# A change to a kernel

A Trainium2 kernel in raw Bass. Each change is traced through the code before it is run; then its result is given, and at the end why.

## The inputs

From the reference program:

~~~python
kernel_name = 'mk_seq_preln_d2_jaxref_r8_53b847'
~~~

The reference program's inputs, by name, type and shape:

~~~text
L0_attn_x: float32 [4, 1024, 128]
L0_attn_W_kv: float32 [128, 32]
L0_attn_g_kv: float32 [32]
L0_attn_W_kdec: float32 [32, 128]
L0_attn_W_vdec: float32 [32, 128]
L0_attn_W_q: float32 [128, 64]
L0_attn_W_qdec: float32 [64, 128]
L0_attn_W_krope: float32 [128, 512]
L0_attn_W_qrope: float32 [64, 512]
L0_attn_W_o: float32 [128, 128]
L0_ffn_router_w: float32 [128, 8]
L0_ffn_router_b: float32 [8]
L0_ffn_w1: float32 [8, 128, 1024]
L0_ffn_w2: float32 [8, 512, 128]
L1_attn_Wqkv: float32 [384, 128]
L1_attn_bqkv: float32 [384]
L1_attn_Wout: float32 [128, 128]
L1_attn_bout: float32 [128]
L1_attn_Wgate: float32 [128, 128]
L1_attn_bgate: float32 [128]
L1_attn_pos_bias: float32 [38, 16]
L1_ffn_ln_gamma: float32 [128]
L1_ffn_ln_beta: float32 [128]
L1_ffn_abel_w: float32 [128, 128]
L1_ffn_abel_b: float32 [128]
L1_ffn_moe_gate_w: float32 [128, 8]
L1_ffn_moe_gate_b: float32 [8]
L1_ffn_ew1: float32 [8, 128, 256]
L1_ffn_eb1: float32 [8, 256]
L1_ffn_ew2: float32 [8, 256, 128]
L1_ffn_eb2: float32 [8, 128]
L1_ffn_gens: float32 [3, 128, 128]
L1_ffn_gc_w: float32 [256, 1]
L1_ffn_gc_b: float32 [1]
~~~

## The kernel

This version passes the check below. Parts that the changes do not touch are left out, as marked.

~~~python
import numpy as np
import concourse.bass as bass
from concourse import mybir
from collections import namedtuple
from contextlib import ExitStack
F32 = mybir.dt.float32
F32R = mybir.dt.float32r
BF16 = mybir.dt.bfloat16
U32 = mybir.dt.uint32
ALU = mybir.AluOpType
ACT = mybir.ActivationFunctionType
AX = mybir.AxisListType
B, T, D = 4, 1024, 128
NT = B * T // 128
# ... lines 15 to 20 left out
NE = NT + 7
class Lane:
    def __init__(self, eng, own):
        self.eng, self.own, self.n, self.met, self.stage = eng, own, 0, {}, 0
    def wait_ge(self, sem, n):
        n += sem.base
        if n > self.met.get(sem.h.name, 0):
            self.met[sem.h.name] = n
            self.eng.wait_ge(sem.h, n)
    def then(self, ins):
        self.n += 1
        ins.then_inc(self.own.h, 1)
        self.wait_ge(self.own, self.n)
# ... lines 34 to 38 left out
    def add(self, kind, *at, ring=None):
        n = self.count[kind] = self.count.get(kind, 0) + 1
        slot = before = None
        if ring:
            log, size = self.log[ring], self.slots[ring]
            slot, before = len(log) % size, log[-size] if len(log) >= size else None
            log.append((kind, n))
        w = Work(kind, n, at, slot, before)
        self.items.append(w)
        return w
def run_beside(main, side, late, ratio):
    k = -float(late)
    alive = True
    for _ in main:
        k += 1.0
        while alive and k >= ratio:
            k -= ratio
            try:
                next(side)
            except StopIteration:
                alive = False
    for _ in side:
        pass
def all_of(*parts):
    for part in parts:
        for _ in part:
            pass
class Program:
# ... lines 67 to 70 left out
        self.S = [ctx.enter_context(nc.psum_tensor(f"S{i}", [128, 1024], F32)) for i in range(3)]
# ... lines 72 to 82 left out
    def sem(self, name):
        if name not in self.sems:
            self.sems[name] = Signal(self.ctx.enter_context(self.nc.semaphore(name)), 0)
        return self.sems[name]
# ... lines 87 to 96 left out
    def sb(self, st, name, shape, dt=F32):
        return st.enter_context(self.nc.sbuf_tensor(name, shape, dt))
# ... lines 99 to 115 left out
def free_half(p, lane, w, h):
    if w.before:
        kind, n = w.before
        lane.wait_ge(p.done(kind), 2 * n - 1 + h if kind in BY_HALF else n)
def free_slot(p, lane, w):
    if w.before:
        free_half(p, lane, w, 1)
# ... lines 123 to 126 left out
CAP, RW0 = B * T + 128, 132
class Route0:
    loads = ("rw", "iota", "rb", "tri", "one", "base", "first", "idn")
    def __init__(self, p, st):
        def sb(name, shape, dt=F32):
            return p.sb(st, name, shape, dt)
        self.xs = p.nc.dram_tensor("xs", (8 * CAP + 128, RW0), F32, kind="Internal").ap()
        self.small = {n: sb(n + "0", [128, w]) for n, w in
# ... lines 135 to 137 left out
        self.tri, self.one = sb("tri16", [128, 128], BF16), sb("one16", [128, 128], BF16)
# ... lines 139 to 146 left out
    def pieces(self, o, b, h):
        o.add("ln1", b, h)
        yield
        self.n[b, h] = o.add("ln2", b, h).n
# ... lines 151 to 167 left out
def route0_tensor(p, r, pe, te, w):
    s, S, m, q = w.slot, p.S, r.small, room0(w)
# ... lines 170 to 197 left out
def route0_vector(p, r, dve, ve, w):
    S, s, m, q = p.S, w.slot, r.small, room0(w)
# ... lines 200 to 227 left out
            ve.tensor_copy(r.one[:], m["one"][:])
# ... lines 229 to 240 left out
def route0_gpsimd(p, r, pool, ge, w):
    if w.kind == "send0":
# ... lines 243 to 246 left out
        ge.indirect_dma_start(r.xs, bass.IndirectOffsetOnAxis(r.posu[q][:, i:i + 1], 0), r.xr[q][:, i, :], None).then_inc(p.sem("d_sc0").h, 16)
# ... lines 248 to 251 left out
NEXT = {(3, 0): ("ln1",), (3, 2): ("ln2",), (3, 5): ("ln3",), (3, 6): ("ln4",), (3, 8): ("xnT",), (3, 10): ("kv",),
# ... lines 253 to 255 left out
    for later, kind in enumerate(("rope", "spin", "high", "low")):
        at = 8 + 4 * n + later
# ... lines 258 to 260 left out
class Attn0:
    names = ("wkd", "wvd", "wo0")
    def __init__(self, p, st, route):
        self.route = route
# ... lines 265 to 284 left out
        self.at, self.aT = sb("at", [128, 8, 128]), sb("aT", [128, 512])
# ... lines 286 to 289 left out
    def order(self, o):
# ... lines 291 to 298 left out
        pieces = [(qt, part) for qt in range(7, -1, -1) for part in range(qt // 4 + 1)]
        def flush():
            two = (pend.pop(0), pend.pop(0))
            u, qh, kb = two[1].at[:3]
            o.add("pv", u, qh, two)
# ... lines 304 to 315 left out
        def attend(u):
            for qh in range(2):
                for kb in range(4 * qh + 4):
# ... lines 319 to 321 left out
                    if tails and next(tails[0], 0) == 0:
                        tails.pop(0)
                    yield
        def beside(u, step):
            b, n = u // 8 + 1, u // 4 + 1
            for h in range(2):
                if u >= 8 and (u % 8, step) in ROUTES[h]:
                    next(routes[b - 2, h])
# ... lines 330 to 341 left out
        first("fuse", "ln1", "ln2", "ln3", "ln4", "xnT", ("rope", "cq", 0), ("spin", "cq", 0), ("high", "cq", 0), "kv", ("rope", "cq", 1),
# ... lines 343 to 347 left out
        for u in range(NU):
            for step, _ in enumerate(attend(u)):
# ... lines 350 to 357 left out
def shipped(p, lane, u):
    lane.wait_ge(p.sem(f"d_q{u % 4}"), 256 * (u // 4 + 1))
# ... lines 360 to 364 left out
def attn0_sync(p, k, sp, ye):
# ... lines 366 to 372 left out
    for n in k.route.loads:
        ye.dma_start(k.route.small[n][:], a[n]).then_inc(p.sem("d_r0").h, 16)
    for u in range(NU):
        b, group = u // 8, u // 4
        if u >= 4:
            sp.wait_ge(p.made("st"), 24 * (u - 3))
        for name, tiles, high in (("cq", k.Q, 0), ("ck", k.K, 1)):
            dst = tiles[u % 4]
            if group:
                sp.wait_ge(p.sem("g_rope_l"), 4 * group - (2 if name == "cq" else 0))
            else:
                sp.wait_ge(p.sem("v_rope_l"), 2 if name == "cq" else 4)
            sp.wait_ge(p.done(name), b + 1)
            for h in range(2):
                r, q = 16 * (2 * u % 8 + h), 8 * (2 * u % 16 + h)
                rope, content = k.RH[name][r:r + 16].bitcast(F32), k.CH[name][q:q + 8].bitcast(F32)
                for at, many, src in ((64, 2, rope[:, high]), (96, 1, content[:, high:high + 1]), (104, 2, content),
                                      (0, 4, rope.rearrange("p a b t -> p (a b) t"))):
                    rows = dst[at:at + many * src.shape[0], h, :].bitcast(F32)
                    ye.dma_start(rows, src).then_inc(p.sem(f"d_q{u % 4}").h, 16)
CONSTS0, WEIGHTS0 = 16 * 4, 16 * 8
def attn0_tensor(p, k, pe, te):
    S, A, W = p.S, p.A, k.W
    for w in k.items:
        s = w.slot
        if w.kind not in BY_HALF:
            free_slot(p, pe, w)
        if w.kind in ("rT", "rl", "rk"):
# ... lines 401 to 403 left out
            pe.wait_ge(p.sem("v_xn"), w.n)
# ... lines 405 to 417 left out
        elif w.kind in ("cq", "ck"):
# ... lines 419 to 446 left out
        elif w.kind == "mx":
            u, qt, part = w.at
            Q, K, n = k.Q[u % 4], k.K[u % 4], min(512, 128 * (qt + 1) - 512 * part)
            pe.wait_ge(p.sem("g_ones"), 1)
            shipped(p, pe, u)
            for h in range(2):
                free_half(p, pe, w, h)
                te.matmul(S[s][:, 512 * h:512 * h + n], Q[0:120, h, 128 * qt:128 * qt + 128],
                          K[0:120, h, 512 * part:512 * part + n], start=True, stop=True).then_inc(p.made("mx").h, 1)
# ... lines 456 to 466 left out
        elif w.kind == "pv":
            u, qh, two = w.at
# ... lines 469 to 473 left out
            pe.wait_ge(p.done("st"), 2 * two[1].n)
            if diagonal(two[1]):
                pe.wait_ge(p.sem("g_causal"), diagonal(two[1]))
            for e in two:
# ... lines 478 to 500 left out
    S, a = p.S, p.a
# ... lines 502 to 507 left out
        if w.kind in ("rT", "rhot"):
# ... lines 509 to 537 left out
        elif w.kind in ("cq", "ck"):
# ... lines 539 to 570 left out
def attn0_vector(p, k, dve, ve):
    S, x = p.S, p.x
# ... lines 573 to 578 left out
    for w in k.items:
        s = w.slot
        if w.kind in ("rn", "rl", "rhot", "rpos"):
            route0_vector(p, k.route, dve, ve, w)
        elif w.kind == "ln1" and len(w.at) == 2:
# ... lines 584 to 587 left out
        elif w.kind == "ln1":
# ... lines 589 to 591 left out
        elif w.kind == "ln2":
            k.ln[w.at] = w.n
            ln_mean(p, dve, ve, 4 if len(w.at) == 2 else 8)
        elif w.kind == "ln3":
# ... lines 596 to 603 left out
            ln_apply(p, ve, k.xn, x[:, 8 * b:8 * b + 8, :], range(4, 8)).then_inc(p.sem("v_xn").h, 1)
# ... lines 605 to 618 left out
        elif w.kind in ("cq", "ck"):
# ... lines 620 to 655 left out
        elif w.kind == "mx":
            u, qt, part = w.at
            if u:
                dve.wait_ge(p.made("mxT"), u)
            n = 128 * (qt + 1) - 512 * part
            for h in range(2):
                dve.wait_ge(p.made("mx"), 2 * w.n - 1 + h)
                if part == 0 and qt >= 4:
# ... lines 664 to 700 left out
def attn0_gpsimd(p, k, pool, ge):
# ... lines 702 to 709 left out
    for w in k.items:
        if w.kind == "ln2":
# ... lines 712 to 720 left out
            name, i = w.at[2:]
            c, high = slice(512 * i, 512 * i + 512), 0 if name == "cq" else 1
            pool.wait_ge(p.sem("a_rope"), w.n)
            ge.tensor_tensor(k.RH[name][:, 1 - high, :, c], k.tA[:], k.RH[name][:, high, :, c].bitcast(F32), ALU.subtract).then_inc(p.sem("g_rope_l").h, 1)
        elif w.kind == "mxT":
            u = w.at[0]
            pool.wait_ge(p.done("mxT"), w.n)
            ge.dma_start(k.Q[u % 4][120:121, :, :].rearrange("p h (n d) -> p (h n) d", d=128).bitcast(F32),
                         k.mT[:].bitcast(F32)[:, None, :]).then_inc(p.sem(f"d_m{u % 2}").h, 16)
        elif w.kind == "st" and diagonal(w):
            u, qh, kb, c = w.at
            P, start = k.P[(w.n - 1) % NP0], 0 if kb < 2 else c
            wide = c + 128 - start
            pool.wait_ge(p.done("st"), 2 * w.n)
            pool.wait_ge(p.sem("g_P1"), 1)
            ge.affine_select(P[:, :, start:c + 128], P[:, :, start:c + 128], [[0, 2], [1, wide]], ALU.is_ge, 0.0,
                             base=start - c, channel_multiplier=-1).then_inc(p.sem("g_causal").h, 1)
def barrier(p, lane, eng):
    lane.stage += 1
    if lane.own:
        eng.drain().then_inc(p.sem("stage").h, 1)
    lane.wait_ge(p.sem("stage"), 4 * lane.stage)
# ... lines 743 to 749 stand in the diff
            return p.sb(st, name, shape, dt)
        self.wt = {n: sb(n, [128, 128]) for n in ("uq", "uk", "uv", "uw", "ug", "uo", "bo")}
        self.bias, self.ms, self.bq = sb("bias1", [128, 4]), sb("ms", [128, 5]), sb("bq", [128, 5])
        self.near, self.far = sb("near", [128, 2, 1024]), sb("far", [128, 3, 80])
        self.blk = sb("blk", [128, 16])
        self.yg = sb("yg", [128, 8, 128])
class Ffn0:
    def __init__(self, p, st, route):
        def sb(name, shape, dt=F32):
            return p.sb(st, name, shape, dt)
        self.route = route
        self.ys = p.nc.dram_tensor("ys", (B * T, 128), F32, kind="Internal").ap()
        route.more_room(p, st)
        self.w1, self.w2 = sb("w1", [128, 8 * 1024]), sb("w2", [128, 8 * 512])
        self.small = {n: sb(n + "0", [128, w]) for n, w in (("thr", 256), ("upto", 64), ("tix", 7 * NE), ("t128", NE), ("pads", RW0))}
        self.gm, self.G, self.GT = (sb(n, [128, 3, 128]) for n in ("gm", "G", "GT"))
        self.F = [sb(f"F{i}", [128, 3, 128]) for i in range(2)]
        self.FT = [sb(f"FT{i}", [128, 3, 128]) for i in range(2)]
        self.cnt, self.nt, self.cs, self.jump = (sb(n, [128, 8]) for n in ("cnt0", "nt", "cs", "jump0"))
        self.more, self.upn = sb("more", [128, 256]), sb("upn", [128, 64])
        self.past, self.hop = sb("past", [128, 7 * NE]), sb("hop0", [128, 7 * NE])
        self.et, self.row, self.over, self.gone = (sb(n, [128, NE]) for n in ("et", "row0", "over0", "gone0"))
        self.eti, self.rowi, self.endi = sb("eti", [128, NE], U32), sb("rowi0", [128, NE], U32), sb("endi0", [128, 8], U32)
        self.xg = [sb(f"xg{i}", [128, RW0]) for i in range(NX)]
        self.id = [sb(f"id0{i}", [128, 1], U32) for i in range(4)]
        self.xgT = [sb(f"xgT{i}", [128, 128]) for i in range(NH)]
        self.th, self.uu, self.hT = ([sb(f"{n}{i}", [128, 512]) for i in range(2)] for n in ("th", "uu", "hT"))
        self.hh = [sb(f"hh{i}", [128, 512]) for i in range(NH)]
        self.yo = [sb(f"yo{i}", [128, 128]) for i in range(4)]
        self.items = self.order(p.order)
    def order(self, o):
        start = len(o.items)
        def exponentials():
            o.add("gT", ring="S")
            for d in range(DEG - 1, 0, -1):
                o.add("ex", d, ring="S")
                yield
            o.add("fT", ring="S")
            for n in range(SQ):
                o.add("sq", n, ring="S")
                yield
            o.add("R", ring="S")
# ... lines 792 to 804 stand in the diff
                o.add("turn", t, ring="A")
            if 0 <= t - 1 < NE:
                o.add("up", t - 1, ring="S")
            if 0 <= t - DA < NE:
                o.add("across", t - DA, ring="S")
            if t >= DD:
                o.add("down", t - DD, ring="A")
            if t % 2:
# ... lines 813 to 818 stand in the diff
        ye.dma_start(k.small[n][:], a[n][:, 0:k.small[n].shape[1]]).then_inc(p.sem("d_f0").h, 16)
    ye.dma_start(k.gm[:], a["gm"]).then_inc(p.sem("d_gm").h, 16)
    for e in range(4):
        ye.dma_start(k.w1[:, 2048 * e:2048 * e + 2048], a["w1"][:, 2 * e:2 * e + 2, :].rearrange("p e n -> p (e n)")).then_inc(p.sem("d_w0").h, 16)
        ye.dma_start(k.w2[:, 1024 * e:1024 * e + 1024], a["w2"][:, 2 * e:2 * e + 2, :, :].rearrange("p e j n -> p (e j n)")).then_inc(p.sem("d_w0").h, 16)
    for n in one.wt:
        ye.dma_start(one.wt[n][:], a[n]).then_inc(p.sem("d_a1").h, 16)
    for t, n in ((one.bias, "bias1"), (one.ms, "ms"), (one.near, "near"), (one.far, "far"), (one.blk, "blk")):
        ye.dma_start(t[:], a[n]).then_inc(p.sem("d_a1").h, 16)
# ... lines 828 to 837 stand in the diff
    for t in range(NE):
        if t >= NX:
            sp.wait_ge(p.made("turn"), t - NX + 1)
# ... lines 841 to 846 stand in the diff
    expert = {}
    for w in k.items:
        s = w.slot
        free_slot(p, pe, w)
        if w.kind in ("rT", "rl", "rk"):
            route0_tensor(p, k.route, pe, te, w)
        elif w.kind == "gT":
            pe.wait_ge(p.sem("v_G"), 1)
            turn_over(te, p, S[s], k.G, 3).then_inc(p.made("gT").h, 1)
        elif w.kind == "ex":
            pe.wait_ge(p.done("gT"), 1)
            pe.wait_ge(p.sem("v_F"), w.n)
            for i in range(3):
                ins = te.matmul(S[s][:, 128 * i:128 * i + 128], k.GT[:, i, :], k.F[0][:, i, :], start=True, stop=True)
            ins.then_inc(p.made("ex").h, 1)
        elif w.kind == "fT":
            pe.wait_ge(p.done("ex"), DEG - 1)
            turn_over(te, p, S[s], k.F[0], 3).then_inc(p.made("fT").h, 1)
        elif w.kind == "sq":
            f, ft = k.F[w.at[0] % 2], k.FT[w.at[0] % 2]
            pe.wait_ge(p.done("fT"), 1)
            if w.n > 1:
                pe.wait_ge(p.done("sq"), w.n - 1)
# ... lines 870 to 883 left out
        elif w.kind == "up":
            t = w.at[0]
            pe.wait_ge(p.sem("d_w0"), 16 * 8)
            pe.wait_ge(p.done("turn"), w.n)
            pe.wait_ge(p.sem("v_row0"), 1)
            expert[t] = te.value_load(k.eti[0:1, t:t + 1], min_val=0, max_val=7)
            for c in (0, 512):
                ins = te.matmul(S[s][:, c:c + 512], k.xgT[t % NH][:], k.w1[:, bass.ds(expert[t] * 1024 + c, 512)], start=True, stop=True)
            ins.then_inc(p.made("up").h, 1)
        elif w.kind == "across":
            t = w.at[0]
            pe.wait_ge(p.done("up"), w.n)
            for j in range(4):
                ins = te.transpose(S[s][:, 128 * j:128 * j + 128], k.hh[t % NH][:, 128 * j:128 * j + 128], p.ident[:])
            ins.then_inc(p.made("across").h, 1)
        elif w.kind == "down":
            t = w.at[0]
            pe.wait_ge(p.done("across"), w.n)
            for j in range(4):
                ins = te.matmul(A[s][:, 0:128], k.hT[t % 2][:, 128 * j:128 * j + 128], k.w2[:, bass.ds(expert[t] * 512 + 128 * j, 128)],
                                start=(j == 0), stop=(j == 3))
            ins.then_inc(p.made("down").h, 1)
def ffn0_scalar(p, k, act, se):
    S, A = p.S, p.A
    for w in k.items:
# ... lines 909 to 914 stand in the diff
                act.wait_ge(p.made("up"), w.n - NH)
            se.activation(k.xgT[(w.n - 1) % NH][:], A[s][:, 0:128], ACT.Copy).then_inc(p.done("turn").h, 1)
        elif w.kind == "up":
            act.wait_ge(p.made("up"), w.n)
            if w.n > 2:
                act.wait_ge(p.done("up"), w.n - 2)
            se.activation(k.th[(w.n - 1) % 2][:], S[s][:, 0:512], ACT.Tanh, scale=0.5).then_inc(p.sem("a_tanh").h, 1)
        elif w.kind == "across":
            act.wait_ge(p.made("across"), w.n)
            if w.n > 2:
                act.wait_ge(p.made("down"), w.n - 2)
            se.activation(k.hT[(w.n - 1) % 2][:], S[s][:, 0:512], ACT.Copy).then_inc(p.done("across").h, 1)
def flat(t):
    return t[:].rearrange("p n d -> p (n d)")
def expert_tiles(dve, ve, k, base, first, tix, ne):
    sm = k.small
    by_e = lambda t: t[:].rearrange("p (e k) -> p e k", e=8)
    by_t = lambda t: t[:].rearrange("p (t e) -> p t e", e=7)
    dve.then(ve.tensor_tensor(k.cnt[:], base[:], first[:], ALU.subtract))
    dve.then(ve.tensor_tensor(by_e(k.more), k.cnt[:, :, None].broadcast_to([128, 8, 32]), by_e(sm["thr"]), ALU.is_gt))
    dve.then(ve.tensor_reduce(k.nt[:], by_e(k.more), AX.X, ALU.add))
    ve.tensor_scalar(k.jump[:], k.nt[:], -128.0, float(CAP), ALU.mult, ALU.add)
    dve.then(ve.tensor_tensor(by_e(k.upn), k.nt[:, None, :].broadcast_to([128, 8, 8]), by_e(sm["upto"]), ALU.mult))
# ... lines 938 to 944 left out
    dve.then(ve.scalar_tensor_tensor(k.over[:], k.row[:], -8.0 * CAP, k.gone[:], ALU.add, ALU.mult))
# ... lines 946 to 948 left out
def ffn0_vector(p, k, one, dve, ve):
    S, A, x = p.S, p.A, p.x
    for w in k.items:
        s = w.slot
        if w.kind in ("rn", "rl", "rhot", "rpos"):
            route0_vector(p, k.route, dve, ve, w)
        elif w.kind == "ln1":
# ... lines 956 to 959 left out
        elif w.kind == "ln2":
# ... lines 961 to 963 left out
        elif w.kind == "tiles0":
            dve.wait_ge(p.sem("d_f0"), 16 * len(k.small))
            base = k.route.small["base"]
            dve.wait_ge(p.done("rk"), 2 * B)
            ve.tensor_copy(k.endi[:], base[:]).then_inc(p.sem("v_end0").h, 1)
            expert_tiles(dve, ve, k, base, k.route.small["first"], "tix", NE).then_inc(p.sem("v_row0").h, 1)
# ... lines 970 to 1015 left out
        elif w.kind == "down":
            t = w.at[0]
            dve.wait_ge(p.made("down"), w.n)
            if t >= 4:
                dve.wait_ge(p.sem(f"d_ys{t % 4}"), 16 * (t // 4))
# ... lines 1021 to 1023 left out
def ffn0_gpsimd(p, k, one, pool, ge):
    for w in k.items:
        if w.kind == "ln2":
# ... lines 1027 to 1031 left out
    for t in range(NE):
        pool.wait_ge(p.sem(f"d_xg{t % NX}"), 16 * (t // NX + 1))
        if t > 3:
            pool.wait_ge(p.sem(f"d_ys{t % 4}"), 16 * (t // 4))
# ... lines 1036 to 1038 left out
        ge.indirect_dma_start(k.ys, bass.IndirectOffsetOnAxis(k.id[t % 4][:, 0:1], 0), k.yo[t % 4][:], None,
                              bounds_check=B * T - 1, oob_is_err=False).then_inc(p.sem(f"d_ys{t % 4}").h, 16)
    for i in range(4):
        pool.wait_ge(p.sem(f"d_ys{i}"), 16 * len(range(i, NE, 4)))
RW, G, NC1, NQ1 = 144, 4, 8, 3
class Route1:
    loads = ("mw", "mb", "base", "first", "idt", "cols")
    def __init__(self, p, st, first):
        def sb(name, shape, dt=F32):
            return p.sb(st, name, shape, dt)
        def two(name, shape, dt=F32):
            return [sb(f"{name}{i}", shape, dt) for i in range(2)]
        self.xq = p.nc.dram_tensor("xq", (8 * CAP + 128, RW), F32, kind="Internal").ap()
        self.small = {n: sb(n + "1", [128, w]) for n, w in (("mw", 8), ("mb", 8), ("base", 8), ("first", 8), ("cols", 3))}
        self.small["idt"] = sb("idt", [128, 32, 2])
        self.small["iota"], self.tri, self.one = first.small["iota"], first.tri, first.one
        self.n1, self.nT = two("n1", [128, G, 128]), sb("nT", [128, NC1, 128 * G])
        self.n2 = [two(f"n2{q}", [128, G, RW]) for q in range(NQ1)]
# ... lines 1057 to 1064 left out
    def add(self, o, kind, *at, ring=None, banks=None):
        if (kind, *at) not in self.placed:
            self.placed.add((kind, *at))
            w = o.add(kind, *at, ring=ring)
            if ring:
                self.bank[kind, at[0]] = banks[w.slot]
def route1_tensor(p, r, pe, te, w):
    m, c = r.small, w.at[0]
# ... lines 1073 to 1091 left out
def route1_scalar(p, r, act, se, w):
# ... lines 1093 to 1096 left out
    elif w.kind == "nT":
        act.wait_ge(p.made("nT"), c + 1)
        act.wait_ge(p.sem("d_r1"), 16 * len(r.loads))
        se.activation(r.nT[:, c, :], r.bank["nT", c][:, 0:128 * G], ACT.Identity, bias=r.small["cols"][:, 2:3],
                      scale=r.small["cols"][:, 1:2]).then_inc(p.done("nT").h, 1)
# ... lines 1102 to 1112 left out
def route1_vector(p, r, dve, ve, w):
    m, c = r.small, w.at[0]
# ... lines 1115 to 1167 left out
def route1_gpsimd(p, r, pool, ge, w):
    c = w.at[0]
    if w.kind in ("p1", "p2"):
# ... lines 1171 to 1173 left out
    elif w.kind == "send":
# ... lines 1175 to 1179 left out
        ge.indirect_dma_start(r.xq, bass.IndirectOffsetOnAxis(r.posu[q][:, h, i:i + 1], 0), r.n2[q][h][:, i, :], None).then_inc(p.sem(f"d_xq{q}").h, 16)
# ... lines 1181 to 1183 left out
NCH = 2 * B
PLACES = {(0, 0): (("xo", -3), ("vw", 0, 0), ("bo", 1)), (0, 2): (("xT1", 1),),
          (1, 0): (("k1", 1, 0), ("gate", 0)), (1, 2): (("vw", 0, 1),),
          (2, 0): (("k1", 1, 1),), (2, 1): (("qg", 1),), (2, 2): (("aT1", -2), ("ln1", 2), ("ln2", 2)),
          (3, 0): (("rstd", 2), ("ga", -2), ("gg", 1), ("qm", 1, 0)), (3, 1): (("vt", 1),), (3, 2): (("qm", 1, 1), ("wo1", -2), ("ln3", 2))}
# ... lines 1189 to 1191 left out
class Attn1:
    def __init__(self, p, st, route):
        self.route = route
        def sb(name, shape, dt=F32):
            return p.sb(st, name, shape, dt)
        def two(name, shape):
            return [sb(f"{name}{i}", shape) for i in range(2)]
        self.xn, self.xT = sb("xn1", [128, 4, 128]), sb("xT1", [128, WAY + T])
        self.kT, self.Qm, self.q = two("kT", [128, WAY + 512]), two("Qm", [128, 4, 512]), two("qf", [128, 512])
        self.gT, self.vt = [sb(f"gT{i}", [128, 512]) for i in range(3)], sb("vt", [128, 10, 128])
        self.Vo, self.VB = two("Vo", [128, 5, 4, 128]), two("VB", [128, 16, 8, 18])
        self.prod, self.sc, self.mx = two("prod", [128, 5, 128]), two("sc", [128, 16, 69]), two("mx1", [128, 16])
        self.pr, self.pt = [sb(f"pr{i}", [128, 1024]) for i in range(3)], two("pt", [128, 1024])
# ... lines 1205 to 1207 left out
        self.at, self.ga = two("at1", [128, 4, 128]), sb("ga", [128, 512])
        self.items = self.order(p.order, p.X)
    def order(self, o, X):
        start = len(o.items)
        slotted = ("vw", "aT1", "xT1", "wo1", "k1", "qg", "gg", "vt")
        self.slot = {}
        self.n = {}
        def piece(name, *at):
            w = o.add(name, *at, ring="X" if name in slotted else None)
            self.slot[name, at[0]], self.n[name, at[0]] = w.slot, w.n
        steps = {}
        for name, later, spot in STEPS1:
            steps.setdefault((later, spot), []).append((name, ()))
        for n, (later, spot) in enumerate(SENDS1):
            steps.setdefault((later, spot), []).append(("send", (n // 4, n % 4)))
        def routing(t, spot):
            for late in range(2, -1, -1):
                c = t // 4 - 3 - late
                if 0 <= c < NCH:
                    for name, more in steps.get((t % 4 + 4 * late, spot), ()):
                        self.route.add(o, name, c, *more, ring="X" if name in R1PE else None, banks=X)
        def place(c, i, spot):
            for name, later, *half in PLACES.get((i, spot), ()):
# ... lines 1231 to 1239 stand in the diff
        for t in range(NT + 4):
            c, i = t // 4, t % 4
            if 0 <= t - 3 < NT:
                o.add("lt", t - 3)
            if t + 1 < NT:
                o.add("pd", t + 1)
            if t >= 4:
                self.slot["av", t - 4] = o.add("av", t - 4, ring="V").slot
            if 0 <= t - 3 < NT:
                o.add("pt", t - 3, ring="P")
            if 0 <= t - 1 < NT:
                o.add("fix", t - 1)
            if t < NT:
                o.add("sc", t, ring="C")
                o.add("lo", t, ring="L")
            if 0 <= t - 1 < NT:
                o.add("exp", t - 1)
            place(c, i, 0)
            if t >= 4:
                o.add("out", t - 4)
            place(c, i, 1)
            if c + 2 < NCH and i < 2:
                o.add("add", 4 * (c + 2) + 2 * i)
                o.add("add", 4 * (c + 2) + 2 * i + 1)
            place(c, i, 2)
        for name, c in (("xo", NCH - 2), ("aT1", NCH - 1), ("ga", NCH - 1), ("wo1", NCH - 1), ("xo", NCH - 1)):
            piece(name, c)
        return o.items[start:]
# ... lines 1268 to 1285 stand in the diff
        for n, o in enumerate(FAR):
            a, w = o % 128, 2 + 4 * (c % 2) - o // 128
            ye.dma_start(k.Vo[c % 2][a:128, n, :, :], k.vt[0:128 - a, w:w + 4, :]).then_inc(p.sem(f"d_vo{c % 2}").h, 16)
            if a:
                ye.dma_start(k.Vo[c % 2][0:a, n, :, :], k.vt[128 - a:128, w - 1:w + 3, :]).then_inc(p.sem(f"d_vo{c % 2}").h, 16)
    for n in two.loads:
        ye.dma_start(two.small[n][:], p.a[n]).then_inc(p.sem("d_f1").h, 16)
def attn1_tensor(p, k, one, pe, te):
    C, P, X, L, V = p.C, p.P, p.X, p.L, p.V
    pe.wait_ge(p.sem("d_a1"), LOADS1)
    for w in k.items:
        s = w.slot
        free_slot(p, pe, w)
        if w.kind in R1PE:
            route1_tensor(p, k.route, pe, te, w)
        elif w.kind == "xT1":
            pe.wait_ge(p.sem("v_xn"), B + w.n)
            turn_over(te, p, X[s], k.xn, 4).then_inc(p.made("xT1").h, 1)
        elif w.kind == "k1":
            at = 512 * (w.at[0] % 2) + 352 * w.at[1]
            pe.wait_ge(p.done("xT1"), w.at[0] + 1)
            pe.wait_ge(p.sem("v_pads"), 1)
            te.matmul(X[s][:, 0:352], one.wt["uk"][:], k.xT[:, at:at + 352], start=True, stop=True).then_inc(p.made("k1").h, 1)
# ... lines 1309 to 1326 left out
        elif w.kind == "sc":
            t = w.at[0]
            c, i = t // 4, t % 4
            pe.wait_ge(p.done("k1"), 2 * c + 2)
            pe.wait_ge(p.sem("a_qm"), 2 * c + 2)
            for turn in range(2):
                for j in range(4):
                    for g in (turn, 2 + turn):
                        rows, h = slice(32 * g, 32 * g + 32), 4 * g + j
                        for q in range(4):
                            at = WAY - 32 + 128 * i + 32 * q
                            ins = te.matmul(C[32 * q:32 * q + 32, 64 * h:64 * h + 64], k.Qm[c % 2][rows, j, 128 * i + 32 * q:128 * i + 32 * q + 32],
                                            k.kT[c % 2][rows, at:at + 64], start=True, stop=True, tile_position=(32 * g, 32 * q))
# ... lines 1340 to 1356 left out
        elif w.kind == "av":
# ... lines 1358 to 1361 left out
            for pair in range(8):
                for q in range(4):
                    ins = te.matmul(V[32 * q:32 * q + 32, 18 * pair:18 * pair + 18], k.pt[t % 2][:, 128 * pair + 32 * q:128 * pair + 32 * q + 32],
                                    k.VB[c % 2][:, 4 * i + q, pair, :], start=True, stop=True, tile_position=(0, 32 * q))
# ... lines 1366 to 1376 left out
def attn1_scalar(p, k, one, act, se):
    P, X = p.P, p.X
    for w in k.items:
        s = w.slot
        if w.kind in R1ACT:
            route1_scalar(p, k.route, act, se, w)
        elif w.kind == "xT1":
            c = w.at[0]
            act.wait_ge(p.made("xT1"), w.n)
# ... lines 1386 to 1388 left out
            se.activation(k.xT[:, at:at + 512], X[s], ACT.Copy).then_inc(p.done("xT1").h, 1)
        elif w.kind == "k1":
            c, half = w.at
            act.wait_ge(p.made("k1"), w.n)
# ... lines 1393 to 1396 left out
            se.activation(k.kT[c % 2][:, 352 * half:352 * half + 352], X[s][:, 0:352], ACT.Identity, bias=one.bias[:, 3:4]).then_inc(p.done("k1").h, 1)
        elif w.kind == "qg":
            c = w.at[0]
            act.wait_ge(p.made("qg"), w.n)
            act.wait_ge(p.sem("g_ones1"), 1)
# ... lines 1402 to 1404 left out
        elif w.kind == "qm":
            c = w.at[0]
            act.wait_ge(p.done("qg"), c + 1)
            if c > 1:
                act.wait_ge(p.made("sc"), 4 * (c - 1))
            for j in range(2 * w.at[1], 2 * w.at[1] + 2):
                ins = se.activation(k.Qm[c % 2][:, j, :], k.q[c % 2][:], ACT.Identity, scale=one.ms[:, j:j + 1])
            ins.then_inc(p.sem("a_qm").h, 1)
        elif w.kind == "gg":
            c = w.at[0]
            act.wait_ge(p.made("gg"), w.n)
            act.wait_ge(p.sem("g_ones1"), 1)
            if c > 2:
                act.wait_ge(p.done("aT1"), c - 2)
            se.activation(k.gT[c % 3][:], X[s], ACT.Tanh, bias=one.bias[:, 0:1], scale=0.5).then_inc(p.done("gg").h, 1)
        elif w.kind == "vt":
            c = w.at[0]
            at = 2 + 4 * (c % 2)
            act.wait_ge(p.made("vt"), w.n)
            if c:
                act.wait_ge(p.sem(f"d_vo{(c - 1) % 2}"), VO_LOADS * ((c - 1) // 2 + 1))
            se.activation(k.vt[:, at:at + 4, :], X[s].rearrange("p (n d) -> p n d", d=128), ACT.Copy).then_inc(p.done("vt").h, 1)
# ... lines 1427 to 1433 stand in the diff
                rows = slice(64 * e, 64 * e + 64)
                ins = se.activation(k.VB[c % 2][rows, 8 * half:8 * half + 8, :, 9 * e:9 * e + 8], X[s][rows, :].rearrange("p (n h d) -> p n h d", n=8, h=8), ACT.Copy)
            ins.then_inc(p.done("vw").h, 1)
        elif w.kind == "exp":
            t = w.at[0]
            act.wait_ge(p.sem("v_sub"), w.n)
            if t > 2:
                act.wait_ge(p.made("pt"), t - 2)
            se.activation(k.pr[t % 3][:].rearrange("p (h n) -> p h n", h=16), k.sc[t % 2][:, :, 0:64], ACT.Exp).then_inc(p.sem("a_near").h, 1)
            if t > 4:
                act.wait_ge(p.sem("g_lt"), t - 4)
                act.wait_ge(p.sem("v_far"), t - 4)
            se.activation(k.pl[t % 5][:], k.sc[t % 2][:, :, 64:69], ACT.Exp).then_inc(p.sem("a_far").h, 1)
        elif w.kind == "pt":
            t = w.at[0]
            act.wait_ge(p.made("pt"), w.n)
            if t > 1:
                act.wait_ge(p.made("av"), t - 1)
            se.activation(k.pt[t % 2][:], P[:], ACT.Copy).then_inc(p.done("pt").h, 1)
def attn1_vector(p, k, one, f0, dve, ve):
    C, X, L, V, x = p.C, p.X, p.L, p.V, p.x
    share = f0.route.share
# ... lines 1456 to 1461 left out
    for w in k.items:
        s = w.slot
        if w.kind in R1DVE:
            route1_vector(p, k.route, dve, ve, w)
        elif w.kind == "add":
            n = w.at[0]
            dve.wait_ge(p.sem("v_share"), 1)
            dve.wait_ge(p.sem(f"d_yg{n // 4 % 2}"), 16 * (n // 8 + 1))
            ve.scalar_tensor_tensor(x[:, n, :], one.yg[:, n % 8, :], share[:, n:n + 1], x[:, n, :], ALU.mult, ALU.add).then_inc(p.sem("v_add").h, 1)
        elif w.kind == "ln1":
# ... lines 1472 to 1474 left out
        elif w.kind == "ln2":
            ln_mean(p, dve, ve, 4)
        elif w.kind == "ln3":
            c = w.at[0]
            dve.wait_ge(p.sem("v_mean"), k.n["ln2", c])
            dve.wait_ge(p.sem("g_rstd"), k.n["ln2", c])
            if c:
                dve.wait_ge(p.made("xT1"), c)
            ln_apply(p, ve, k.xn, x[:, 4 * c:4 * c + 4, :], range(4)).then_inc(p.sem("v_xn").h, 1)
# ... lines 1484 to 1509 left out
            dve.then(ve.tensor_tensor(k.den[:], k.den[:], o[:, :, 8], ALU.add))
            ve.reciprocal(k.rec[:], k.den[:]).then_inc(p.sem("v_far").h, 1)
            dve.wait_ge(p.sem("g_lt"), w.n)
            num = k.num[:].rearrange("p (h d) -> p h d", d=8)
            dve.then(ve.tensor_tensor(num, k.lg[t % 3][:].rearrange("p (h d) -> p h d", d=8), o[:, :, 0:8], ALU.add))
            dve.wait_ge(p.sem("v_far"), w.n)
            if c > 1:
                dve.wait_ge(p.made("aT1"), c - 1)
            ve.tensor_tensor(k.at[c % 2][:, i, :].rearrange("p (h d) -> p h d", d=8), num,
                             k.rec[:, :, None].broadcast_to([128, 16, 8]), ALU.mult).then_inc(p.done("av").h, 1)
        elif w.kind == "ga":
            c = w.at[0]
            s = k.slot["aT1", c]
            dve.wait_ge(p.made("aT1"), w.n)
            dve.wait_ge(p.sem("v_gate"), c + 1)
            if w.n > 1:
                dve.wait_ge(p.made("wo1"), w.n - 1)
            ve.scalar_tensor_tensor(k.ga[:], X[s], one.bias[:, 1:2], k.gT[c % 3][:], ALU.add, ALU.mult).then_inc(p.done("aT1").h, 1)
        elif w.kind == "xo":
            c = w.at[0]
            s = k.slot["wo1", c]
            xc = x[:, 4 * c:4 * c + 4, :].rearrange("p n d -> p (n d)")
            dve.wait_ge(p.made("wo1"), w.n)
# ... lines 1533 to 1542 stand in the diff
    for w in k.items:
        if w.kind in R1POOL:
            route1_gpsimd(p, k.route, pool, ge, w)
        elif w.kind == "rstd":
# ... lines 1547 to 1552 stand in the diff
            pool.wait_ge(p.sem("v_xn"), B + w.n)
            ge.tensor_tensor(xc, xc, one.wt["bo"][:, None, :].broadcast_to([128, 4, 128]), ALU.add).then_inc(p.sem("g_bo").h, 1)
        elif w.kind == "pd":
            t = w.at[0]
            c, i = t // 4, t % 4
            q, kT, prod = k.q[c % 2][:, 128 * i:128 * i + 128], k.kT[c % 2], k.prod[t % 2]
            pool.wait_ge(p.done("k1"), 2 * c + 2)
            pool.wait_ge(p.done("qg"), c + 1)
            if t > 1:
                pool.wait_ge(p.made("lo"), t - 1)
            for n, o in enumerate(FAR):
                at = WAY + 128 * i - o
                ins = ge.tensor_tensor(prod[:, n, :], q, kT[:, at:at + 128], ALU.mult)
            ins.then_inc(p.sem("g_prod").h, 1)
        elif w.kind == "lt":
            t = w.at[0]
            c, i = t // 4, t % 4
            pool.wait_ge(p.sem("a_far"), w.n)
            pool.wait_ge(p.sem(f"d_vo{c % 2}"), VO_LOADS * (c // 2 + 1))
            v = k.Vo[c % 2][:, :, i, :].rearrange("p n (h d) -> p n h d", d=8)
            if t:
                pool.wait_ge(p.sem("g_lt"), t)
            share = k.pl[t % 5][:].rearrange("p h n -> p n h")[:, :, :, None].broadcast_to([128, 5, 16, 8])
# ... lines 1576 to 1584 left out
class Ahead2:
    loads = ("aw", "abr", "gca", "gcb", "thr", "upto", "tix1", "t128", "pads")
    def __init__(self, p, st):
        shapes = (("aw", 128), ("abr", 128), ("gca", 128), ("gcb", 128), ("thr", 256), ("upto", 64), ("tix1", 7 * NE1), ("t128", NE1), ("pads", RW))
        self.small = {n: p.sb(st, n + "1", [128, w]) for n, w in shapes}
class Ffn1:
    def __init__(self, p, st, route, ahead):
        self.route, self.dd, self.loads, self.small = route, route.dd, ahead.loads, ahead.small
        def sb(name, shape, dt=F32):
            return p.sb(st, name, shape, dt)
        def two(name, shape, dt=F32):
# ... lines 1596 to 1598 left out
        self.small.update({n: route.small[n] for n in ("cols", "base", "first")})
# ... lines 1600 to 1606 left out
        self.eti, self.rowi, self.endi = sb("eti1", [128, NE1], U32), sb("rowi", [128, NE1], U32), sb("endi", [128, 8], U32)
# ... lines 1608 to 1615 left out
        self.mo, self.gd = two("mo", [128, 4, 128]), two("gd", [128, 4, 128])
        self.s0, self.s1, self.gt = (two(n, [128, 4]) for n in ("s0m", "s1m", "gt"))
# ... lines 1618 to 1682 left out
def ffn1_sync(p, k, sp, ye):
# ... lines 1684 to 1687 left out
    sp.wait_ge(p.sem("d_f1"), 16 * len(k.loads))
    ye.dma_start(k.xq[8 * CAP:8 * CAP + 128, :], k.small["pads"][:]).then_inc(p.sem("d_pad").h, 16)
    sp.wait_ge(p.sem("v_end"), 1)
    for e in range(8):
        end = ye.value_load(k.endi[0:1, e:e + 1], min_val=0, max_val=8 * CAP - 128)
        ye.dma_start(k.xq[bass.ds(end, 128), :], k.small["pads"][:]).then_inc(p.sem("d_pad").h, 16)
    sp.wait_ge(p.sem("d_pad"), 16 * 9)
    for q in range(NQ1):
        sp.wait_ge(p.sem(f"d_xq{q}"), 16 * 2 * G * len(range(q, NC1, NQ1)))
    sp.wait_ge(p.sem("v_row"), 1)
    for t in range(NE1):
        if t >= NX1:
            sp.wait_ge(p.made("turn1"), t - NX1 + 1)
            sp.wait_ge(p.sem("v_id"), t - NX1 + 1)
        row = ye.value_load(k.rowi[0:1, t:t + 1], min_val=0, max_val=8 * CAP)
        ye.dma_start(k.xg[t % NX1][:], k.xq[bass.ds(row, 128), :]).then_inc(p.sem(f"d_xh{t % NX1}").h, 16)
    for i in range(NY1):
        sp.wait_ge(p.sem(f"d_yq{i}"), 16 * len(range(i, NE1, NY1)))
    o_v = p.out.rearrange("(n p) d -> p n d", p=128)
    y_v = k.yq.rearrange("(u p r) d -> u p (r d)", u=8, p=128)
    for u in range(8 + NB1):
        if u < 8:
            if u >= NB1:
                sp.wait_ge(p.sem("v_mo"), u - NB1 + 1)
                sp.wait_ge(p.sem("g_sum"), u - NB1 + 1)
            ye.dma_start(k.y[u % NB1][:].rearrange("p i h d -> p (i h d)"), y_v[u]).then_inc(p.sem(f"d_yb{u % NB1}").h, 16)
        if u >= NB1:
            n = 4 * (u - NB1)
            sp.wait_ge(p.sem("v_out"), u - NB1 + 1)
            ye.dma_start(o_v[:, n:n + 4, :], p.x[:, n:n + 4, :]).then_inc(p.sem("d_out").h, 16)
    sp.wait_ge(p.sem("d_out"), 16 * 8)
def ffn1_tensor(p, k, pe, te):
    S, A = p.S, p.A
    for w in k.items:
        s = w.slot
        free_slot(p, pe, w)
        if w.kind in R1PE:
            route1_tensor(p, k.route, pe, te, w)
        elif w.kind == "ab":
            pe.wait_ge(p.sem("d_f1"), 16 * len(k.loads))
            pe.wait_ge(p.done("nT"), w.at[0] + 1)
            for i in range(G):
                c = slice(128 * i, 128 * i + 128)
                ins = te.matmul(S[s][:, c], k.route.nT[:, w.at[0], c], k.small["aw"][:], start=True, stop=True)
# ... lines 1732 to 1753 left out
        elif w.kind == "down1":
            t = w.at[0]
            pe.wait_ge(p.done("up1"), w.n)
            expert = te.value_load(k.eti[0:1, t:t + 1], min_val=0, max_val=7)
            for j in range(2):
                ins = te.matmul(A[s][:, 0:129], k.h[t % 4][:, 128 * j:128 * j + 128], k.er[:, bass.ds(expert * 258 + 129 * j, 129)],
                                start=(j == 0), stop=(j == 1))
            ins.then_inc(p.made("down1").h, 1)
def ffn1_scalar(p, k, act, se):
    S = p.S
    cols = k.small["cols"]
    for w in k.items:
        s = w.slot
        if w.kind in R1ACT:
# ... lines 1768 to 1811 left out
def ffn1_vector(p, k, dve, ve):
    S, A, x = p.S, p.A, p.x
    sm = k.small
# ... lines 1815 to 1821 left out
    for w in k.items:
        s = w.slot
        if w.kind in R1DVE:
            route1_vector(p, k.route, dve, ve, w)
        elif w.kind == "tiles":
            ve.tensor_copy(k.endi[:], sm["base"][:]).then_inc(p.sem("v_end").h, 1)
# ... lines 1828 to 1837 left out
        elif w.kind == "turn1":
            t = w.at[0]
            expert[t] = ve.value_load(k.eti[0:1, t:t + 1], min_val=0, max_val=7)
            if t > 3:
                dve.wait_ge(p.done("up1"), t - 3)
            ve.tensor_copy(k.w[t % 4][:], k.e1[:, bass.ds(expert[t] * 258, 258)]).then_inc(p.sem("v_w").h, 1)
# ... lines 1844 to 1849 left out
        elif w.kind == "down1":
# ... lines 1851 to 1854 left out
            ve.tensor_tensor(k.yo[t % NY1][:, 0:129], A[s][:, 0:129], k.er[:, bass.ds(expert[t] * 129 + 16 * 129, 129)], ALU.add).then_inc(p.done("down1").h, 1)
# ... lines 1856 to 1881 left out
def ffn1_gpsimd(p, k, pool, ge):
    for w in k.items:
        if w.kind in R1POOL:
            route1_gpsimd(p, k.route, pool, ge, w)
        elif w.kind == "down1":
# ... lines 1887 to 1889 left out
            ge.indirect_dma_start(k.yq, bass.IndirectOffsetOnAxis(k.id[t % 8][:, 0:1], 0), k.yo[t % NY1][:], None,
# ... lines 1891 to 1909 left out
def program(nc, a, out):
    ctx = ExitStack()
    p = Program(nc, ctx, a, out)
    route = Route0(p, ctx)
# ... lines 1914 to 1918 left out
    two = Ahead2(p, ctx)
    one = Ahead1(p, ones)
    with ExitStack() as st:
        f0 = Ffn0(p, st, route)
# ... lines 1923 to 1925 left out
    with ExitStack() as st:
        f1 = Ffn1(p, st, route1, two)
    for kind, old in (("xT1", "xnT"), ("aT1", "aT"), ("k1", "turn"), ("gg", "wo"), ("qg", "up"), ("vt", "across"), ("vw", "down"), ("sc", "sq"),
# ... lines 1929 to 1933 left out
    for i in range(2):
        p.again(f"d_ys{i}", f"d_m{i}", 16 * NU // 2)
    for i in range(NX1):
        p.again(f"d_xh{i}", f"d_xg{i}", 16 * len(range(i, NE, NX)))
    for i in range(4):
        p.again(f"d_yq{i}", f"d_ys{i}", 16 * len(range(i, NE, 4)))
    p.again("d_xq0", "d_sc0", 16 * NT)
    for new, old, n in (("v_id", "a_near", NT), ("v_w", "a_far", NT), ("v_mo", "v_sub", NT), ("g_sum", "v_far", NT), ("v_out", "g_lt", NT),
                        ("a_gd", "v_gate", NCH), ("a_gate", "g_bo", NCH), ("g_gate", "v_add", NT), ("v_pos", "a_ex", 2 * B), ("v_oh", "v_hot", 2 * B),
                        ("a_n2", "v_negmax", 2 * B)):
        p.again(new, old, n)
    with ctx:
        block = ctx.enter_context(nc.Block())
        @block.sync
        def _(eng):
            sp, ye = Lane(eng, None), nc.sync
            attn0_sync(p, a0, sp, ye)
            barrier(p, sp, ye)
            ffn0_sync(p, f0, one, sp, ye)
            barrier(p, sp, ye)
            attn1_sync(p, a1, one, f0, two, sp, ye)
            barrier(p, sp, ye)
            ffn1_sync(p, f1, sp, ye)
        @block.gpsimd
        def _(eng):
            pool, ge = Lane(eng, p.sem("own_pool")), nc.gpsimd
            attn0_gpsimd(p, a0, pool, ge)
            barrier(p, pool, ge)
            ffn0_gpsimd(p, f0, one, pool, ge)
# ... lines 1963 to 1967 left out
        def _(eng):
            act, se = Lane(eng, p.sem("own_act")), nc.scalar
            attn0_scalar(p, a0, act, se)
            barrier(p, act, se)
            ffn0_scalar(p, f0, act, se)
# ... lines 1973 to 1977 left out
        def _(eng):
            dve, ve = Lane(eng, p.sem("own_dve")), nc.vector
            attn0_vector(p, a0, dve, ve)
            barrier(p, dve, ve)
            ffn0_vector(p, f0, one, dve, ve)
            barrier(p, dve, ve)
            attn1_vector(p, a1, one, f0, dve, ve)
# ... lines 1985 to 1987 left out
        def _(eng):
            pe, te = Lane(eng, p.sem("own_pe")), nc.tensor
            attn0_tensor(p, a0, pe, te)
            barrier(p, pe, te)
            ffn0_tensor(p, f0, pe, te)
# ... lines 1993 to 1996 left out
def constants():
# ... lines 1998 to 2002 left out
    return {
# ... lines 2004 to 2011 left out
        "tix": spread(np.repeat(np.arange(NE, dtype=np.float32), 7)),
# ... lines 2013 to 2015 left out
def rows(w, n=128):
# ... lines 2017 to 2023 left out
def layout(i):
    d = dict(constants())
    d.update({
# ... lines 2027 to 2031 left out
        "wkd": rows(i["L0_attn_W_kdec"]),
        "wvd": rows(i["L0_attn_W_vdec"]),
        "wo0": i["L0_attn_W_o"],
        "wkv": i["L0_attn_W_kv"],
        "gkv": rows(i["L0_attn_g_kv"].reshape(32, 1)),
# ... lines 2037 to 2049 left out
    d.update({
# ... lines 2051 to 2061 left out
        "bo": spread(i["L1_attn_bout"]),
# ... lines 2063 to 2066 left out
        "base": spread(CAP * np.arange(8, dtype=np.float32)), "first": spread(CAP * np.arange(8, dtype=np.float32)),
        "idt": (8 * np.arange(128)[:, None, None] + np.array([1024 * (n // 4) + 2 * (n % 4) for n in range(NT)])[None, :, None] + np.arange(2)[None, None, :]).astype(np.float32),
        "tix1": spread(np.repeat(np.arange(NE1, dtype=np.float32), 7)), "t128": spread(128 * np.arange(NE1, dtype=np.float32)),
        "pads": np.where(np.arange(RW)[None, :] == 128, 2.0 ** 20 + np.arange(128)[:, None], 0).astype(np.float32),
# ... lines 2071 to 2088 left out
~~~

## The check

Each version is built for the chip and then run in the instruction-level simulator with its race detector on. The run must end, and the outputs must be finite and agree with the reference within bounds. A version can fail by a data race, a semaphore race, a deadlock, NaN or inf, wrong values, a read of memory that it has not written, or a refusal by the build. The simulator fills memory that was never written with NaN and refuses most reads of bytes that still belong to an earlier tile. The race detector takes semaphore waits and drains, with what follows from them, as order. Queue order serves between TensorE's matmuls and transposes, except in the row-tile case below; on another engine it does not order a compute instruction's write after an earlier compute instruction's read, whatever the distance. It also counts as data races, when nothing orders them, two engines on one PSUM bank and 32-partition quadrant, reads included; two matmuls from different row tiles of one tiling mode into one bank and quadrant; and two Pool instructions in which different Q7 cores both read or both write the same 16 partitions, the cores being counted from each operand's start partition. A wait on an engine's compute instruction covers its earlier compute instructions. Most reads of SBUF or PSUM bytes last written under another tensor's name are refused, padding included.

## Change 1, to the kernel above

~~~diff
--- before.py
+++ after.py
@@ -743,7 +743,7 @@
 SQ, DEG = 10, 9
 NX, NH = 6, 4
 DA, DD = 3, 4
-EXP_AHEAD = 3
+HEAD_EXPS = 5
 class Ahead1:
     def __init__(self, p, st):
         def sb(name, shape, dt=F32):
@@ -792,13 +792,17 @@
         one, two = (self.route.pieces(o, B - 1, h) for h in range(2))
         for half in (one, one, two):
             next(half)
+        steps = exponentials()
+        for part in (one, two, one, two, one, two, one, one, two, one):
+            next(part)
         o.add("G0")
-        steps = exponentials()
-        for part in (one, two, one, steps, one, steps, two, steps, one, two, steps, one, steps, two, one, steps, two, one, steps, two, steps, one, one,
-                     two, two, two, two):
+        next(steps)
+        for part in (two, one, two):
             next(part)
         o.add("tiles0")
-        for _ in range(EXP_AHEAD):
+        for part in (one, one, two, two, two, two):
+            next(part)
+        for _ in range(HEAD_EXPS):
             next(steps)
         for t in range(NE + DD):
             if t < NE:
@@ -813,6 +817,11 @@
                 next(steps, None)
         all_of(steps)
         return o.items[start:]
+def pad_regions(p, k, lane, eng, experts):
+    lane.wait_ge(p.sem("v_end0"), 1)
+    for e in experts:
+        end = eng.value_load(k.endi[0:1, e:e + 1], min_val=0, max_val=8 * CAP - 128)
+        eng.dma_start(k.route.xs[bass.ds(end, 128), :], k.small["pads"][:]).then_inc(p.sem("d_pad0").h, 16)
 def ffn0_sync(p, k, one, sp, ye):
     a = p.a
     for n in k.small:
@@ -828,10 +837,7 @@
     sp.wait_ge(p.sem("d_f0"), 16 * len(k.small))
     xs = k.route.xs
     ye.dma_start(xs[8 * CAP:8 * CAP + 128, :], k.small["pads"][:]).then_inc(p.sem("d_pad0").h, 16)
-    sp.wait_ge(p.sem("v_end0"), 1)
-    for e in range(8):
-        end = ye.value_load(k.endi[0:1, e:e + 1], min_val=0, max_val=8 * CAP - 128)
-        ye.dma_start(xs[bass.ds(end, 128), :], k.small["pads"][:]).then_inc(p.sem("d_pad0").h, 16)
+    pad_regions(p, k, sp, ye, range(0, 8, 2))
     sp.wait_ge(p.sem("d_pad0"), 16 * 9)
     sp.wait_ge(p.sem("d_sc0"), 16 * NT)
     sp.wait_ge(p.sem("v_row0"), 1)
@@ -841,6 +847,13 @@
             sp.wait_ge(p.sem("g_id"), t - NX + 1)
         row = ye.value_load(k.rowi[0:1, t:t + 1], min_val=0, max_val=8 * CAP)
         ye.dma_start(k.xg[t % NX][:], xs[bass.ds(row, 128), :]).then_inc(p.sem(f"d_xg{t % NX}").h, 16)
+    for i in range(4):
+        sp.wait_ge(p.sem(f"d_ys{i}"), 16 * len(range(i, NE, 4)))
+    for c in range(2):
+        load_experts(p, k, one, ye, c)
+def load_experts(p, k, one, ye, c):
+    rows = k.ys.rearrange("(c p r) d -> c p (r d)", c=NCH, p=128)[c]
+    ye.dma_start(one.yg[:, 4 * (c % 2):4 * (c % 2) + 4, :].rearrange("p i d -> p (i d)"), rows).then_inc(p.sem(f"d_yg{c % 2}").h, 16)
 LOADS1 = 16 * 12
 def ffn0_tensor(p, k, pe, te):
     S, A = p.S, p.A
@@ -909,6 +922,9 @@
         s = w.slot
         if w.kind in ("rT", "rhot"):
             route0_scalar(p, k.route, act, se, w)
+        elif w.kind == "tiles0":
+            act.wait_ge(p.sem("d_f0"), 16 * len(k.small))
+            pad_regions(p, k, act, se, range(1, 8, 2))
         elif w.kind == "turn":
             act.wait_ge(p.made("turn"), w.n)
             if w.n > NH:
@@ -1231,9 +1247,13 @@
                 if 0 <= c + later < NCH:
                     piece(name, c + later, *half)
             routing(4 * c + i, spot)
-        for n in range(8):
+        for n in range(4):
             o.add("add", n)
-        for name, *at in (("ln1", 0), ("ln2", 0), ("rstd", 0), ("ln3", 0), ("bo", 0), ("xT1", 0), ("ln1", 1), ("ln2", 1), ("rstd", 1), ("k1", 0, 0), ("k1", 0, 1),
+        for name in ("ln1", "ln2", "rstd"):
+            piece(name, 0)
+        for n in range(4, 8):
+            o.add("add", n)
+        for name, *at in (("ln3", 0), ("bo", 0), ("xT1", 0), ("ln1", 1), ("ln2", 1), ("rstd", 1), ("k1", 0, 0), ("k1", 0, 1),
                           ("qg", 0), ("qm", 0, 0), ("qm", 0, 1), ("gg", 0), ("vt", 0), ("ln3", 1)):
             piece(name, *at)
         o.add("pd", 0)
@@ -1268,18 +1288,13 @@
 VO_LOADS = 16 * 9
 def attn1_sync(p, k, one, f0, two, sp, ye):
     route = k.route
-    ys = f0.ys.rearrange("(c p r) d -> c p (r d)", c=NCH, p=128)
-    def load(c):
-        ye.dma_start(one.yg[:, 4 * (c % 2):4 * (c % 2) + 4, :].rearrange("p i d -> p (i d)"), ys[c]).then_inc(p.sem(f"d_yg{c % 2}").h, 16)
     for n in route.loads:
         ye.dma_start(route.small[n][:], p.a[n]).then_inc(p.sem("d_r1").h, 16)
-    load(0)
-    load(1)
     sp.wait_ge(p.sem("v_pads"), 1)
     for c in range(NCH):
         if c + 2 < NCH:
             sp.wait_ge(p.sem("v_add"), 4 * c + 4)
-            load(c + 2)
+            load_experts(p, f0, one, ye, c + 2)
         sp.wait_ge(p.done("vt"), c + 1)
         if c > 1:
             sp.wait_ge(p.sem("g_lt"), 4 * (c - 1))
@@ -1427,7 +1442,7 @@
         elif w.kind == "vw":
             c, half = w.at
             act.wait_ge(p.made("vw"), w.n)
-            act.wait_ge(p.sem("g_ones1"), 1)
+            act.wait_ge(p.sem("g_VB"), min(c + 1, 2))
             if c > 1:
                 act.wait_ge(p.made("av"), 4 * (c - 1))
             for e in range(2):
@@ -1533,10 +1548,6 @@
             dve.wait_ge(p.sem("g_bo"), c + 1)
             ve.tensor_tensor(xc, xc, X[s], ALU.add).then_inc(p.done("wo1").h, 1)
 def attn1_gpsimd(p, k, one, pool, ge):
-    for v in k.VB:
-        pool.then(ge.memset(v[:], 0.0))
-        pool.then(ge.memset(v[0:64, :, :, 8:9], 1.0))
-        pool.then(ge.memset(v[64:128, :, :, 17:18], 1.0))
     pool.wait_ge(p.sem("d_a1"), LOADS1)
     pool.then(ge.tensor_tensor(one.bq[:, 0:1], one.ms[:, 4:5], one.bias[:, 2:3], ALU.mult))
     ge.memset(k.num[:], 0.0).then_inc(p.sem("g_ones1").h, 1)
@@ -1547,6 +1558,11 @@
             pool.wait_ge(p.sem("v_mean"), k.n["ln2", w.at[0]])
             pool.then(ge.tensor_scalar(p.rs[:, 0:4], p.mv[:, 0:4, 1], 1e-5, 1.0, ALU.add, ALU.mult))
             ge.tensor_tensor(p.rs[:, 0:4], p.rs[:, 0:4], p.half[:, 0:4], ALU.pow).then_inc(p.sem("g_rstd").h, 1)
+            if w.at[0] < 2:
+                v = k.VB[w.at[0]]
+                pool.then(ge.memset(v[:], 0.0))
+                ge.memset(v[0:64, :, :, 8:9], 1.0)
+                ge.memset(v[64:128, :, :, 17:18], 1.0).then_inc(p.sem("g_VB").h, 1)
         elif w.kind == "bo":
             c = w.at[0]
             xc = p.x[:, 4 * c:4 * c + 4, :]
~~~

### Trace

1. Hunks in order.
- H1: `EXP_AHEAD = 3` becomes `HEAD_EXPS = 5`.
- H2: `Ffn0.order` is reordered. The route pieces `one` and `two`, `G0`, `tiles0` and the exponential steps move, which alters slots on ring S.
- H3: new `pad_regions`; waits `v_end0`, reads `endi` and `pads`, writes DRAM `xs`, adds to `d_pad0`.
- H4: SP pads only experts 0, 2, 4, 6.
- H5: SP waits `d_ys0..3` at the end of ffn0 and loads `yg` chunks 0 and 1 on `d_yg0`, `d_yg1`.
- H6: ACT handles `tiles0`: waits `d_f0` and pads experts 1, 3, 5, 7.
- H7: attn1 prologue; adds 4 to 7 move behind `ln1`, `ln2`, `rstd` of chunk 0.
- H8: the two early `yg` loads leave `attn1_sync`; later ones go through `load_experts`.
- H9: ACT `vw` waits `g_VB` at `min(c + 1, 2)` instead of `g_ones1`.
- H10, H11: the `VB` memsets move from the start of `attn1_gpsimd` into `rstd` for chunks 0 and 1.

2. H1, H2: counts. `exponentials` yields DEG − 1 = 8 times plus SQ = 10 times, 18 in all. The head takes 1 + 5 = 6, so no bare `next(steps)` runs out. The old order took 7 + 3 = 10; the rest go through `next(steps, None)` and `all_of(steps)`. The old tuple calls `one` at positions 1, 3, 5, 9, 12, 15, 18, 22, 23, which is 9 times. It calls `two` at 2, 7, 10, 14, 17, 20, 24, 25, 26, 27, which is 10 times. With 7 `steps` that gives 26; the tuple holds 27 entries with positions counted again as one, two, one, steps, one, steps, two, steps, one, two, steps, one, steps, two, one, steps, two, one, steps, two, steps, one, one, two, two, two, two: `one` 9, `steps` 8, `two` 10. The old head therefore took 8 + 3 = 11 steps. The new code calls `one` 6 + 1 + 2 = 9 times and `two` 4 + 2 + 4 = 10 times. The totals match.

3. H2: does `tiles0` now wait on something placed after it? DVE at `tiles0` has `dve.wait_ge(p.done("rk"), 2 * B)`. Counting the three opening calls, `one` has had 2 + 6 + 1 = 9 of 11 calls before `tiles0`, and `two` has had 1 + 4 + 2 = 7 of 11. If the last `rk` or the item that signals it done came after the seventh call of `two`, DVE or ACT would block on a later item of its own queue. The body of `pieces` (lines 151 to 167) is left out, so this stays open. The position of `G0` depends on lines 970 to 1015, also left out; `gT` is added directly after it and waits `v_G`.

4. H3, H4, H6: `d_pad0`. SP adds 16 for the tail pad and 4 × 16 for even experts; ACT adds 4 × 16. The total is 144 = `16 * 9`, and the only wait is at that full value, so every increment is needed. ACT's reads of `pads` are covered by the `d_f0` wait, its `endi` reads by `v_end0`. A DMA from ACT is a plain fp32 copy, and the Trainium skill, "DMA: Bandwidth & Descriptors", lists ACT with SP as a hardware-DGE issuer. Pad rows start at each expert's `end`; `CAP = B * T + 128` leaves 128 spare rows per expert, so the eight targets are disjoint. ACT blocks at `tiles0` until DVE reaches its own `tiles0`, which needs only items placed earlier, subject to step 3.

5. H5, H8: `ys` and `yg`. SP waits each `d_ys{i}` at `16 * len(range(i, NE, 4))` = 160, 160, 160, 144 for NE = 39, the same totals Pool waits for, so all scatters into `ys` have landed. `yg` belongs to `one` (`Ahead1`), whose weights are already loaded during ffn0, so it is live then. Nothing reads it in ffn0. DVE's `add` n waits `d_yg{n // 4 % 2}` at `16 * (n // 8 + 1)`: 16 for n = 0 to 7, unchanged. The reload for c = 0 still follows `v_add` ≥ 4. `NCH` is a module global, bound before `program` runs. These hunks close.

6. H7. `ln1` of chunk 0 reads tiles 0 to 3, added before it; `ln1` of chunk 1 still follows adds 4 to 7. The body of `ln1` (lines 1472 to 1474) is left out; a wait on `v_add` at 4 for chunk 0 can be met by adds 0 to 3. `v_add` counts in the same order n = 0, 1, …, so no wait changes meaning.

7. H9. `rstd` 0 and 1 are both in the prologue, so `g_VB` reaches 2 before the loop. `vw` c = 0 waits 1, every later chunk waits 2. ACT writes columns 0:8 and 9:17 of `VB` after that. PE `av` reads `VB` through a wait in lines 1358 to 1361, left out. The dropped `g_ones1` wait guarded only the old memsets, `bq` and `num`, and `vw` reads neither of the last two.

8. H10, H11: neighbours on Pool for chunk 0.
- `pool.then(ge.memset(v[:], 0.0))`: waited on, so it is complete before the next instruction.
- `ge.memset(v[0:64, :, :, 8:9], 1.0)`: partitions 0 to 63, no increment, no wait.
- `ge.memset(v[64:128, :, :, 17:18], 1.0)`: partitions 64 to 127, increments `g_VB`.
The old code wrapped all three in `pool.then`; two waits are gone. Do the second and third conflict? The bytes differ. Under the Pool rule they would conflict only if different cores wrote the same 16 partitions. The second writes partitions 0 to 63 with cores 0 to 3, the third 64 to 127; no partition is shared. The `g_VB` wait covers the second memset, since a wait on a compute instruction covers earlier compute instructions of the engine.

9. The first memset against the unwaited `pow` before it: `p.rs` and `v[:]` both start at partition 0 across 128 partitions, so each group has the same core. No conflict there.

10. The third memset against what follows. Counted from its start partition 64, cores 0 to 3 write partitions 64 to 127. No Pool wait follows it. After `rstd` 0 the next Pool item is `bo` 0: `pool.wait_ge(p.sem("v_xn"), B + w.n)`, then `ge.tensor_tensor(xc, xc, ...)` writes `p.x` from partition 0, so cores 4 to 7 write partitions 64 to 127. Different cores write the same 16 partitions. Does the `v_xn` wait order them? `v_xn` comes from DVE `ln3` 0, which waits `v_mean` and `g_rstd`. `g_rstd` is raised by the `pow`, issued before the memsets, so it does not cover them. `g_VB` is awaited only by ACT `vw`, and the first `vw` sits at place (0, 0), after `bo` 0. The lines just before `bo`'s wait are printed in the diff: `c` and `xc` only. The Trainium skill, "GPSIMD Engine Reference", states that consecutive Pool instructions are no barrier between Q7 cores. The pair is unordered, and the check's rule names cores and partitions, not bytes. The same holds after `rstd` 1, where `pd` 0 writes `prod` from partition 0.

11. Weighing. A deadlock at `tiles0` would come earlier but rests on unseen lines, and nothing printed shows it. The lost `pool.then` on the memset that starts at partition 64 leaves it unordered against the `bo` write on every schedule. The forecast is a data race between Pool cores in the attn1 prologue.

Verdict before the run: it fails with a data race (chance of passing: 22 in 100).

### Result

The version failed with a data race.

~~~text
RaceCondition: Serialization hazard (Pool instruction with Q7 core 0 writing SBUF partitions 64-79 then Pool instruction with Q7 core 4 writing SBUF partitions 64-79): the earlier instruction is Pool instruction #485 and engine Pool is only synchronized with Pool instructions through #483 when the current instruction issues; two Q7 cores both reading, or both writing, the same 16 SBUF partitions at the same time can corrupt data and hang the Pool engine (seen on trn2 hardware). Make the Pool engine wait for the earlier instruction's completion before it issues the current one.
Earlier instruction:
I-3903 :  PL Memset out=[dt.float32@VB0_set+147473:[[2304, 64], [18, 128]]] mode=Const constant=1065353216  update:S[g_VB]++1
Current instruction:
I-3905 :  PL TensorTensor wait:S[v_xn]>=5 out=[dt.float32@x_set:[[4096, 128], [1, 512]]] in=[dt.float32@x_set:[[4096, 128], [1, 512]], dt.float32@bo_set:[[128, 128], [0, 4], [1, 128]]] op=AluOpType.add  update:S[g_bo]++1
~~~

## Trying a fix

Step 10 names this fault: I-3903 (#485) is the `VB0` memset from partition 64, I-3905 the `bo` write of `x`. Pool is synchronized only through #483, the awaited full memset; `v_xn>=5` adds nothing. A Pool wait on `g_VB` must follow each third memset.

~~~diff
--- before.py
+++ after.py
@@ -1564,4 +1564,5 @@
                 ge.memset(v[0:64, :, :, 8:9], 1.0)
                 ge.memset(v[64:128, :, :, 17:18], 1.0).then_inc(p.sem("g_VB").h, 1)
+                pool.wait_ge(p.sem("g_VB"), w.at[0] + 1)
         elif w.kind == "bo":
             c = w.at[0]
~~~

The wait sees 1 after `rstd` 0 and 2 after `rstd` 1, raised by the memset just before it, so it cannot block, and both `bo` 0 and `pd` 0 come behind it. The memsets from partitions 0 and 64 share no partitions. No semaphore, count or space changes. What remains is a second fault hidden behind this one, in the moved `yg` loads, the chunk 0 norm or the `VB` readers in left-out lines; steps 5 to 7 show none. Chance of passing: 87 in 100.

The patched version passed the check.

The pass confirms that a Pool wait on the last memset closes the reported pair; the patched version was not run on a chip. It cures the fault and keeps every hunk, giving up only the overlap of the last two memsets with the Pool item behind them. Both uses, chunks 0 and 1, share the mended line, and no other printed place needs mending. No run tested a hunk alone, so none is proven by itself.

## Why change 1 failed

The deciding rule comes from the check and the message: two Q7 cores that write the same 16 partitions need a wait that covers the earlier instruction, or an explicit drain, whatever the bytes, and the cores are counted from each operand's start partition. In the passing kernel `pool.then` wrapped all three memsets, so each was complete before the next Pool instruction. The message says that such a pair can corrupt data and hang the Pool engine, as seen on trn2.

The trace in hindsight. Step 10 decided it and named the reported pair.

Step 2 miscounted before it corrected itself: `steps` stands at positions 4, 6, 8, 11, 13, 16, 19 and 21 of the old tuple, which is 8 times, so "The old order took 7 + 3 = 10" is false (it took 11), and so is "With 7 `steps` that gives 26" as a count of that tuple, which holds 27 entries.

Steps 3, 6 and 7 left points open on left-out lines. The patched version keeps those lines and passes, which settles the `tiles0` deadlock doubt in the simulator. The message reports only the pair after `rstd` 0. That the pair after `rstd` 1 was unordered too rests on the printed lines alone, since parts of the code between are left out and no run reported it; the same wait closes it in any case.

To carry over. When Pool instructions are moved or lose their `pool.then`, look for two whose operands start at different partitions, so that different cores both read or both write the same 16 partitions, even in different tensors. Check that Pool waits for the completion of the earlier one, or of a Pool compute instruction issued after it, before it issues the later one.
